# A change to a kernel

A Trainium2 kernel in raw Bass. Each change is traced through the code before it is run; then its result is given, and at the end why.

## The inputs

From the reference program:

~~~python
kernel_name = 'mk_rec_standalone_d1_rec_r8_23d28b'
_drawn_inputs = setup_inputs
def setup_inputs(seed: int=0):
    np.random.seed(seed)
    _w = jnp.asarray
    def _rec_inputs():
        import jax
        import jax.numpy as jnp
        _rk = jax.random.key(seed)
        r_inputs = -0.000611745 + 1.00059 * jax.random.normal(jax.random.fold_in(_rk, 1), (2048, 39, 16), jnp.float32)
        return r_inputs
    r_inputs = _rec_inputs()
    def _L0_rec_setup():
        import jax, jax.numpy as jnp
        import numpy as np
        B, M, K = (512, 39, 16)
        CIN_LAYERS = [128, 128, 128]
        key = jax.random.key(seed)
        ks = jax.random.split(key, 8)
        inputs = jax.random.normal(ks[0], (B, M, K), jnp.float32)
        params = {}
        h = M
        for i, f in enumerate(CIN_LAYERS):
            params[f'W{i}'] = jax.random.normal(ks[1 + 2 * i], (h * M, f), jnp.float32) * 0.05
            params[f'b{i}'] = jnp.zeros((f,), jnp.float32)
            h = f // 2
        out_size = sum((f // 2 for f in CIN_LAYERS))
        params['W_lin'] = jax.random.normal(ks[7], (out_size, 1), jnp.float32) * 0.05
        return {'inputs': inputs, **params}
    _L0_rec_all = _L0_rec_setup()
    _L0_rec_in = {k: v for k, v in _L0_rec_all.items() if k in ('W0', 'b0', 'W1', 'b1', 'W2', 'b2', 'W_lin')}
    del _L0_rec_all
    return {'r_inputs': r_inputs, 'L0_rec_W0': _L0_rec_in['W0'], 'L0_rec_b0': _L0_rec_in['b0'], 'L0_rec_W1': _L0_rec_in['W1'], 'L0_rec_b1': _L0_rec_in['b1'], 'L0_rec_W2': _L0_rec_in['W2'], 'L0_rec_b2': _L0_rec_in['b2'], 'L0_rec_W_lin': _L0_rec_in['W_lin']}
def setup_inputs(seed=0):
    import zlib
    import numpy as np
    out = dict(_drawn_inputs(seed))
    spreads = {'L0_rec_b0': (0.0, 0.1), 'L0_rec_b1': (0.0, 0.1), 'L0_rec_b2': (0.0, 0.458)}
    factors = {}
    for name, (base, spread) in spreads.items():
        noise = np.random.default_rng([zlib.crc32(name.encode()), seed]).standard_normal(out[name].shape)
        drawn = base * np.exp(spread * noise) if base else spread * noise
        out[name] = jnp.asarray(drawn.astype(out[name].dtype))
    for name, factor in factors.items():
        out[name] = (out[name] * factor).astype(out[name].dtype)
    return out
~~~

## The kernel

This version passes the check below.

~~~python
from contextlib import ExitStack
import concourse.bass as bass
from concourse import mybir
F32 = mybir.dt.float32
ALU = mybir.AluOpType
ACT = mybir.ActivationFunctionType
P = 128
QUAD = 32
BANK = 512
def cin_kernel(nc, x, w0, w0_mirror, w1, w2, b0, b1, b2, w_lin, out, dims):
    BATCH, M, K, F = dims
    HALF = F // 2
    NBLK = x.shape[0]
    NB = x.shape[2]
    BB = NB // K
    D = (M + 1) // 2
    DPC = P // M
    C0 = (D - 2) // DPC
    IC = M - QUAD
    ROWS0 = [DPC * M + (IC if c < 2 else 0) for c in range(C0)]
    QPT = P // QUAD
    T = M // QPT
    T2, T1 = T, T + 1
    CHUNKS = [(0, t) for t in range(T)] + [(0, T2)] + [(1, t) for t in range(T)] + [(0, T1)]
    CH = len(CHUNKS)
    ORDER = [CH - 1] + list(range(CH - 1))
    RUNS = [(0, 1), (1, 1), (2, 2), (4, 2), (6, 2), (8, 2), (10, 1), (11, 1), (12, 2), (14, 2), (16, 2), (18, 2)]
    RUN_OF = [n for n, (_, w) in enumerate(RUNS) for _ in range(w)]
    NR = len(RUNS)
    X0_GROUPS = [(0, 1), (1, 2), (2, 4), (4, C0)]
    XB_GROUPS = [(0, 1), (1, 3), (3, 5), (5, T)]
    NH = NB // BANK
    RING = 10
    U = 2
    assert NH == 2 and 2 * CH % RING == 0 and NBLK % U == 0 and HALF == 2 * QUAD and M == QPT * T + 3
    assert D == DPC * C0 + 2 and DPC * M + IC <= P
    STEPS = NBLK // U
    ROT_LOADS = [DPC + 1, DPC + 1, DPC, DPC]
    BC_T1, BC_T2 = len(XB_GROUPS), len(XB_GROUPS) + 1
    BC_LOADS = [QPT] * len(XB_GROUPS) + [1, 2]
    SMALL = 7
    ON_CHIP = range(2, C0)
    WRAP = M + DPC * C0 - 1
    W0_FIRST = (2, 4)
    W0_REST = [(0, 2), (4, C0 + 1)]
    W1_PARTS = [(CH - 1, CH), (0, 5), (5, CH - 1)]
    ORDER_FIRST = [CH - 1, *range(5), *range(T + 2, T + 6), T + 1, T, 5, 6, T + 6, T + 7, 7, 8, T + 8, T + 9]
    GATHERS = 1 + len(ON_CHIP)
    TAIL_RUNS, TAIL = 8, 12
    LAST = NBLK - 1
    assert BATCH == P // QUAD * BANK
    with ExitStack() as ctx:
        def sb(name, shape):
            return ctx.enter_context(nc.sbuf_tensor(name, shape, F32))
        def ps(name, shape):
            return ctx.enter_context(nc.psum_tensor(name, shape, F32))
        def sem(name):
            return ctx.enter_context(nc.semaphore(name))
        w0_sb = sb("w0_sb", [P, C0 + 1, F])
        w1_sb = sb("w1_sb", [P, CH, F])
        w2_sb = sb("w2_sb", [P, CH, HALF])
        bias = sb("bias", [P, 3])
        wl_col = sb("wl_col", [P, 2])
        ones = sb("ones", [P, QUAD])
        x_rep = sb("x_rep", [P, NB])
        x_rot = sb("x_rot", [P, C0, NB])
        x_seed = sb("x_seed", [P, NB])
        x_rep_s = sb("x_rep_s", [P, BANK])
        x_rot_s = sb("x_rot_s", [P, BANK])
        x_bc = sb("x_bc", [P, U, T + 2, NB])
        prev = [[sb(f"prev{l}{a}", [P, NB]) for a in range(2)] for l in (1, 2)]
        prod = sb("prod", [P, RING, NB])
        w0m_sb = prod[:, RING - 1, 0:(C0 + 1) * F].rearrange("p (c f) -> p c f", f=F)
        x_all = prod[:, 0, :]
        distance = prod[:, 1, 0:GATHERS * DPC * M]
        one_hot = prod[:, 2, 0:GATHERS * DPC * M].rearrange("p (n j) -> p n j", n=GATHERS)
        res01 = [sb("res01", [P, NB]), x_seed]
        res2 = sb("res2", [P, BANK])
        sum01 = sb("sum01", [P, BB])
        sum2 = sb("sum2", [P, BB])
        pool = sb("pool", [P, BATCH])
        left2 = sb("left2", [P, NB])
        y_sb = x_seed[:, 0:BANK]
        acc0 = ps("acc0", [P, NH, BANK])
        acc1 = ps("acc1", [P, NH, BANK])
        acc2 = ps("acc2", [P, U, BANK])
        acc_y = ps("acc_y", [P, BANK])
        spare = acc2
        w0_loaded = sem("w0_loaded")
        w0_first_loaded = sem("w0_first_loaded")
        w0_cleared = sem("w0_cleared")
        w0_ready = sem("w0_ready")
        w1_loaded = [sem(f"w1_loaded{n}") for n in range(len(W1_PARTS))]
        x_all_loaded = sem("x_all_loaded")
        distance_ready = sem("distance_ready")
        one_hot_ready = sem("one_hot_ready")
        rep_made = sem("rep_made")
        rep_copied = sem("rep_copied")
        rot_made = sem("rot_made")
        w2_loaded = sem("w2_loaded")
        small_loaded = sem("small_loaded")
        ones_ready = sem("ones_ready")
        split_loaded = sem("split_loaded")
        pairs_asked = sem("pairs_asked")
        rep_loaded = sem("rep_loaded")
        seed_cleared = sem("seed_cleared")
        seed_loaded = sem("seed_loaded")
        seed_spread = sem("seed_spread")
        rot_loaded = [sem(f"rot_loaded{g}") for g in range(len(X0_GROUPS))]
        bc_loaded = [[sem(f"bc_loaded{u}{g}") for g in range(len(XB_GROUPS) + 2)]
                     for u in range(U)]
        prod0_ready = sem("prod0_ready")
        prod_ready = sem("prod_ready")
        chunk_used = sem("chunk_used")
        split_used = sem("split_used")
        left_asked = sem("left_asked")
        acc0_full = sem("acc0_full")
        acc2_full = sem("acc2_full")
        prev_ready = [sem(f"prev{l}_ready") for l in (1, 2)]
        res01_ready = sem("res01_ready")
        res2_ready = sem("res2_ready")
        res2_cleared = sem("res2_cleared")
        sum01_ready = sem("sum01_ready")
        sum2_ready = sem("sum2_ready")
        pooled01 = sem("pooled01")
        pooled2 = sem("pooled2")
        y_ready = sem("y_ready")
        y_copied = sem("y_copied")
        y_stored = sem("y_stored")
        block = ctx.enter_context(nc.Block())
        @block.sync
        def _(sp):
            def rows_of(i, first, ap, col=0):
                base = x[i, first:first + 1, col:NB]
                return bass.AP(tensor=base.tensor, offset=base.offset, ap=ap)
            def load_split(i):
                for h in range(NH):
                    rows = slice(HALF * h, HALF * h + HALF)
                    src = rows_of(i, IC, [[NB, QUAD], [0, 2], [1, BANK]], BANK * h)
                    sp.dma_start(x_rep_s[rows, :], src).then_inc(split_loaded, 16)
                    src = rows_of(i, IC + D - 2, [[NB, QUAD], [NB, 2], [1, BANK]], BANK * h)
                    sp.dma_start(x_rot_s[rows, :], src).then_inc(split_loaded, 16)
            def load_rot(i, g):
                c0, c1 = X0_GROUPS[g]
                for d in range(DPC):
                    src = rows_of(i, DPC * c0 + d, [[NB, M], [DPC * NB, c1 - c0], [1, NB]])
                    sp.dma_start(x_rot[M * d:M * d + M, c0:c1, :], src).then_inc(rot_loaded[g], 16)
                if g < 2:
                    src = x[i, D - 2 + g:D - 2 + g + IC, :]
                    sp.dma_start(x_rot[DPC * M:DPC * M + IC, g, :], src).then_inc(rot_loaded[g], 16)
            def load_pairs(i):
                for r, n in ((0, 48), (48, 48), (96, ROWS0[0] - 96)):
                    sp.dma_start(x_rep[r:r + n, :], x[i, r % M:r % M + n, :]).then_inc(rep_loaded, 16)
                for g in range(len(X0_GROUPS)):
                    load_rot(i, g)
            def load_bc(i, u):
                for g, (t0, t1) in enumerate(XB_GROUPS):
                    for q in range(QPT):
                        src = rows_of(i, QPT * t0 + q, [[0, QUAD], [QPT * NB, t1 - t0], [1, NB]])
                        sp.dma_start(x_bc[QUAD * q:QUAD * q + QUAD, u, t0:t1, :], src).then_inc(bc_loaded[u][g], 16)
                for q in range(2):
                    src = rows_of(i, QPT * T + q, [[0, HALF], [1, NB]])
                    sp.dma_start(x_bc[HALF * q:HALF * q + HALF, u, T2, :], src).then_inc(bc_loaded[u][BC_T2], 16)
                src = rows_of(i, M - 1, [[0, P], [1, NB]])
                sp.dma_start(x_bc[:, u, T1, :], src).then_inc(bc_loaded[u][BC_T1], 16)
            for g in range(2):
                for r0, r1 in ((0, 48), (48, WRAP)):
                    sp.dma_start(x_all[HALF * g + r0:HALF * g + r1, :], x[0, r0:r1, :]).then_inc(x_all_loaded, 16)
            c = slice(*W0_FIRST)
            sp.dma_start(w0_sb[:, c, :], w0[:, c, :]).then_inc(w0_first_loaded, 16)
            sp.dma_start(w0m_sb[:, c, :], w0_mirror[:, c, :]).then_inc(w0_first_loaded, 16)
            for c0, c1 in W0_REST:
                sp.dma_start(w0_sb[:, c0:c1, :], w0[:, c0:c1, :]).then_inc(w0_loaded, 16)
                sp.dma_start(w0m_sb[:, c0:c1, :], w0_mirror[:, c0:c1, :]).then_inc(w0_loaded, 16)
            sp.dma_start(x_rep[DPC * M:DPC * M + IC, :], x[0, 0:IC, :]).then_inc(rep_loaded, 16)
            for g in range(2):
                load_rot(0, g)
            load_split(0)
            for n, (c0, c1) in enumerate(W1_PARTS):
                sp.dma_start(w1_sb[:, c0:c1, :], w1[:, c0:c1, :]).then_inc(w1_loaded[n], 16)
            sp.dma_start(w2_sb[:], w2).then_inc(w2_loaded, 16)
            sp.wait_ge(acc0_full, 1)
            load_split(1)
            load_pairs(1)
            load_bc(1, 1)
            sp.wait_ge(split_used, 2)
            load_split(2)
            sp.wait_ge(acc0_full, 2)
            load_pairs(2)
            sp.wait_ge(prod_ready, 2 * NR)
            load_bc(2, 0)
            sp.wait_ge(split_used, 3)
            load_split(3)
            sp.wait_ge(acc0_full, 3)
            load_pairs(3)
            sp.wait_ge(prod_ready, 4 * NR)
            load_bc(3, 1)
            with sp.Fori(1, STEPS - 1) as j:
                for u in range(U):
                    i = j * U + u
                    sp.wait_ge(split_used, i + 2)
                    load_split(i + 2)
                    sp.wait_ge(acc0_full, i + 2)
                    sp.sem_inc(pairs_asked, 1)
                    load_pairs(i + 2)
                    sp.wait_ge(prod_ready, i * (2 * NR) + 2 * NR)
                    load_bc(i + 2, u)
            sp.wait_ge(y_copied, 1)
            y_rows = x_seed[0:P - QUAD + 1:QUAD, 0:BANK]
            sp.dma_start(out, y_rows).then_inc(y_stored, 16)
            sp.wait_ge(y_stored, 16)
        @block.vector
        def _(dve):
            def seed(t):
                rows = ((0, HALF, T), (HALF, P, T + 1)) if t == T2 else ((0, P, T + 2 if t == T1 else t),)
                for r0, r1, row in rows:
                    nc.vector.stream_shuffle(x_bc[r0:r1, 0, t, :], x_seed[r0:r1, :],
                                             [row] * QUAD).then_inc(seed_spread, 1)
            def product_split(i):
                dve.wait_ge(split_loaded, i * (32 * NH) + 32 * NH)
                nc.vector.tensor_tensor(x_rot_s[:], x_rot_s[:], x_rep_s[:], ALU.mult).then_inc(prod0_ready, 1)
            def product0(c, rot):
                nc.vector.tensor_tensor(x_rot[0:ROWS0[c], c, :], rot, x_rep[0:ROWS0[c], :],
                                        ALU.mult).then_inc(prod0_ready, 1)
            def product0_made(n, rot):
                dve.wait_ge(rot_made, n + 1)
                product0(ON_CHIP[n], rot[0:DPC * M, :, :].rearrange("p h n -> p (h n)"))
            def products0(i):
                dve.wait_ge(rep_loaded, i * (16 * 3) + 16)
                for g, (c0, c1) in enumerate(X0_GROUPS):
                    before = 1 if g < 2 else 0
                    dve.wait_ge(rot_loaded[g], i * (16 * ROT_LOADS[g]) + before * (16 * ROT_LOADS[g]))
                    for c in range(c0, c1):
                        product0(c, x_rot[0:ROWS0[c], c, :])
            def product(layer, n, u, phase=0, order=ORDER):
                pos, w = RUNS[n]
                a, t = CHUNKS[order[pos]]
                s = (phase + pos) % RING
                old, new = prev[layer - 1][a], x_bc[:, u, t, :]
                if layer == 2 and t == T1:
                    k = slice(HALF * u, HALF * u + HALF)
                    mul = nc.vector.tensor_tensor(left2[k, :], old[k, :], new[k, :], ALU.mult)
                elif w == 2:
                    twice = old[:].rearrange("p (o n) -> p o n", o=1).to_broadcast([P, w, NB])
                    mul = nc.vector.tensor_tensor(prod[:, s:s + w, :], twice, x_bc[:, u, t:t + w, :], ALU.mult)
                elif t == T1:
                    for h in range(NH):
                        k, cols = slice(HALF * h, HALF * h + HALF), slice(BANK * h, BANK * h + BANK)
                        mul = nc.vector.tensor_tensor(prod[k, s, cols], old[k, cols], new[k, cols], ALU.mult)
                else:
                    mul = nc.vector.tensor_tensor(prod[:, s, :], old[:], new, ALU.mult)
                mul.then_inc(prod_ready, 1)
            def products1_seeded():
                spread = {0: 1, 1: 2, 2: 4, 3: 6, 7: 8, 8: 10, 10: 12}
                late = {6: (T2,), 7: (5, 6), 9: (7, 8)}
                for n, (pos, w) in enumerate(RUNS):
                    if n in spread:
                        dve.wait_ge(seed_spread, spread[n])
                    if pos in (0, 6):
                        dve.wait_ge(prev_ready[0], 1 if pos == 0 else 2)
                    dve.wait_ge(chunk_used, pos + w)
                    product(1, n, 0, order=ORDER_FIRST)
                    for t in late.get(n, ()):
                        seed(t)
            def products1(i, u, loads, first, phase=0):
                group = {t0: g for g, (t0, _) in enumerate(XB_GROUPS)}
                group[T1], group[T2] = BC_T1, BC_T2
                for n, (pos, w) in enumerate(RUNS):
                    a, t = CHUNKS[ORDER[pos]]
                    if a == 0 and t in group:
                        dve.wait_ge(bc_loaded[u][group[t]], loads * (16 * BC_LOADS[group[t]]))
                    if pos in (0, 11):
                        dve.wait_ge(prev_ready[0], i * 2 + (1 if pos == 0 else 2))
                    dve.wait_ge(chunk_used, first + pos + w)
                    product(1, n, u, phase)
            def products2(i, u, first, part=range(NR)):
                for n in part:
                    pos, w = RUNS[n]
                    if pos in (0, 11):
                        dve.wait_ge(prev_ready[1], i * 2 + (1 if pos == 0 else 2))
                    if pos > 0:
                        dve.wait_ge(chunk_used, first + pos + w)
                    product(2, n, u)
            def channel_sum(total, res):
                return nc.vector.tensor_reduce(total[:], res[:].rearrange("p (k b) -> p b k", b=BB),
                                               mybir.AxisListType.X, ALU.add)
            def channel_sum01(i, a):
                dve.wait_ge(res01_ready, i * 2 + 3)
                dve.wait_ge(pooled01, i + 1)
                channel_sum(sum01, res01[a]).then_inc(sum01_ready, 1)
                dve.wait_ge(sum01_ready, i + 3)
                nc.vector.tensor_scalar(pool[:, bass.ds(i * BB, BB)], sum01[:], wl_col[:, 0:1], None,
                                        ALU.mult).then_inc(pooled01, 1)
            def channel_sum2(i):
                dve.wait_ge(res2_ready, i + 3)
                dve.wait_ge(pooled2, i + 1)
                channel_sum(sum2, res2).then_inc(sum2_ready, 1)
                dve.wait_ge(sum2_ready, i + 2)
                dve.wait_ge(pooled01, i + 2)
                column = pool[:, bass.ds(i * BB, BB)]
                nc.vector.scalar_tensor_tensor(column, sum2[:], wl_col[:, 1:2], column, ALU.mult,
                                               ALU.add).then_inc(pooled2, 1)
            nc.vector.memset(ones[:], 1.0).then_inc(ones_ready, 1)
            nc.vector.memset(res2[:], 0.0).then_inc(res2_cleared, 1)
            dve.sem_inc(sum01_ready, 2)
            dve.sem_inc(sum2_ready, 1)
            dve.sem_inc(pooled01, 1)
            dve.sem_inc(pooled2, 1)
            dve.wait_ge(distance_ready, 2)
            for g in range(2):
                k = slice(HALF * g, HALF * g + HALF)
                nc.vector.tensor_scalar(one_hot[k, :, :].rearrange("p n j -> p (n j)"), distance[k, :],
                                        float(HALF * g), None, ALU.is_equal).then_inc(one_hot_ready, 1)
            dve.wait_ge(w0_first_loaded, 32)
            c = slice(*W0_FIRST)
            nc.vector.tensor_tensor(w0_sb[:, c, :], w0_sb[:, c, :], w0m_sb[:, c, :], ALU.add).then_inc(w0_ready, 1)
            dve.wait_ge(rep_copied, 1)
            product0_made(0, spare)
            product0_made(1, acc1)
            dve.wait_ge(w0_loaded, 64)
            nc.vector.memset(w0m_sb[0:M, 0, :], 0.0).then_inc(w0_cleared, 1)
            dve.wait_ge(w0_cleared, 1)
            for c0, c1 in W0_REST:
                nc.vector.tensor_tensor(w0_sb[:, c0:c1, :], w0_sb[:, c0:c1, :], w0m_sb[:, c0:c1, :],
                                        ALU.add).then_inc(w0_ready, 1)
            product0_made(2, spare)
            dve.wait_ge(seed_loaded, 16 * 2 * QPT)
            seed(T1)
            product0_made(3, acc1)
            dve.wait_ge(rep_loaded, 16)
            for c in range(2):
                dve.wait_ge(rot_loaded[c], 16 * ROT_LOADS[c])
                product0(c, x_rot[0:ROWS0[c], c, :])
            product_split(0)
            for t in range(5):
                seed(t)
            products1_seeded()
            product_split(1)
            products0(1)
            products2(0, 0, CH)
            product_split(2)
            products1(1, 1, 1, 2 * CH)
            products0(2)
            dve.wait_ge(small_loaded, 16 * SMALL)
            channel_sum01(0, 0)
            products2(1, 1, 3 * CH)
            with dve.Fori(1, STEPS - 1) as j:
                for u in range(U):
                    i = j * U + u
                    product_split(i + 1)
                    products1(i, u, j + u, i * (2 * CH))
                    channel_sum2(i - 2)
                    products0(i + 1)
                    channel_sum01(i - 1, 1 - u)
                    products2(i, u, i * (2 * CH) + CH)
            n = (LAST - 1) * (2 * CH)
            product_split(LAST)
            products1(LAST - 1, 0, STEPS - 1, n)
            channel_sum2(LAST - 3)
            products0(LAST)
            channel_sum01(LAST - 2, 1)
            products2(LAST - 1, 0, n + CH, range(TAIL_RUNS))
            products1(LAST, 1, STEPS, n + CH + TAIL, TAIL)
            channel_sum2(LAST - 2)
            products2(LAST - 1, 0, n + 2 * CH, range(TAIL_RUNS, NR))
            channel_sum01(LAST - 1, 0)
            products2(LAST, 1, n + 3 * CH)
            channel_sum2(LAST - 1)
            channel_sum01(LAST, 1)
            channel_sum2(LAST)
            dve.wait_ge(y_ready, 1)
            nc.vector.tensor_copy(y_sb, acc_y[:]).then_inc(y_copied, 1)
        @block.gpsimd
        def _(pool):
            nc.gpsimd.iota(distance[:, 0:DPC * M], [[0, DPC], [-1, M]], base=0, channel_multiplier=1,
                           allow_small_or_imprecise_dtypes=True).then_inc(distance_ready, 1)
            pool.wait_ge(distance_ready, 1)
            nc.gpsimd.iota(distance[:, DPC * M:], [[-DPC, len(ON_CHIP)], [-1, DPC], [-1, M]],
                           base=-DPC * ON_CHIP[0], channel_multiplier=1,
                           allow_small_or_imprecise_dtypes=True).then_inc(distance_ready, 1)
            pool.wait_ge(distance_ready, 2)
            nc.gpsimd.memset(x_seed[:], 0.0).then_inc(seed_cleared, 1)
        @block.tensor
        def _(pe):
            def split(acc, w, rhs, start, stop):
                for h in range(NH):
                    k = slice(HALF * h, HALF * h + HALF)
                    for o in range(2):
                        f = slice(HALF * o, HALF * o + HALF)
                        mm = nc.tensor.matmul(acc[f, h, :], w[k, f], rhs[h], start=start, stop=stop)
                return mm
            def full(acc, w, rhs, start, stop):
                for h in range(NH):
                    mm = nc.tensor.matmul(acc[:, h, :], w, rhs[:, BANK * h:BANK * h + BANK], start=start, stop=stop)
                return mm
            def keep_warm(n):
                for _ in range(n):
                    nc.tensor.matmul(acc_y[:], res2[:, 0:P], res2[:], start=True, stop=True)
            def gather(acc, n):
                for h in range(NH):
                    k = slice(HALF * h, HALF * h + WRAP)
                    mm = nc.tensor.matmul(acc[0:DPC * M, h, :], one_hot[k, n, :], x_all[k, BANK * h:BANK * h + BANK],
                                          start=True, stop=True)
                return mm
            def layer0_first():
                pe.wait_ge(one_hot_ready, 2)
                pe.wait_ge(x_all_loaded, 64)
                gather(acc1, 0).then_inc(rep_made, 1)
                gather(spare, 1).then_inc(rot_made, 1)
                pe.wait_ge(rep_copied, 1)
                gather(acc1, 2).then_inc(rot_made, 1)
                for n, c in enumerate([*ON_CHIP, 0, 1]):
                    pe.wait_ge(w0_ready, 1 if c in range(*W0_FIRST) else 1 + len(W0_REST))
                    pe.wait_ge(prod0_ready, n + 1)
                    full(acc0, w0_sb[0:ROWS0[c], c, :], x_rot[0:ROWS0[c], c, :], n == 0, False)
                    if n < 2:
                        gather([spare, acc1][n], n + 3).then_inc(rot_made, 1)
                pe.wait_ge(prod0_ready, C0 + 1)
                split(acc0, w0_sb[:, C0, :], [x_rot_s[0:HALF, :], x_rot_s[HALF:P, :]],
                      False, True).then_inc(acc0_full, 1)
            def layer0_split(i):
                pe.wait_ge(prod0_ready, i * (C0 + 1) + 1)
                pe.sem_inc(left_asked, 1)
                split(acc0, w0_sb[:, C0, :], [x_rot_s[0:HALF, :], x_rot_s[HALF:P, :]],
                      True, False).then_inc(split_used, 1)
            def layer0(i):
                for c in range(C0):
                    pe.wait_ge(prod0_ready, i * (C0 + 1) + c + 2)
                    k = ROWS0[c]
                    mm = full(acc0, w0_sb[0:k, c, :], x_rot[0:k, c, :], False, c == C0 - 1)
                mm.then_inc(acc0_full, 1)
            def layer1(i, runs, phase=0, ahead=True, order=ORDER, parts=()):
                pe.wait_ge(res01_ready, i * 2 + 1)
                for pos, c in enumerate(order):
                    for n, (c0, c1) in enumerate(parts):
                        if c in range(c0, c1) and not any(k in range(c0, c1) for k in order[:pos]):
                            pe.wait_ge(w1_loaded[n], 16)
                    pe.wait_ge(prod_ready, runs + RUN_OF[pos] + 1)
                    s = (phase + pos) % RING
                    if pos == 0:
                        pe.sem_inc(left_asked, 1)
                        split(acc1, w1_sb[:, c, :], [prod[0:HALF, s, 0:BANK], prod[HALF:P, s, BANK:NB]],
                              True, False).then_inc(chunk_used, 1)
                        if ahead:
                            pe.wait_ge(res01_ready, i * 2 + 2)
                            layer0_split(i + 1)
                    else:
                        full(acc1, w1_sb[:, c, :], prod[:, s, :], False, pos == CH - 1).then_inc(chunk_used, 1)
            def layer2(i, u, runs, part=range(1, CH)):
                if part[0] == 1:
                    pe.wait_ge(res2_ready, i + 1)
                for pos in part:
                    pe.wait_ge(prod_ready, runs + RUN_OF[pos] + 1)
                    for h in range(NH):
                        mm = nc.tensor.matmul(acc2[HALF * h:HALF * h + HALF, u, :], w2_sb[:, ORDER[pos], :],
                                              prod[:, pos % RING, BANK * h:BANK * h + BANK],
                                              start=(pos == 1), stop=False)
                    mm.then_inc(chunk_used, 2 if pos == 1 else 1)
            def layer2_left(blocks=range(U)):
                for u in blocks:
                    k = slice(HALF * u, HALF * u + HALF)
                    for h in range(NH):
                        mm = nc.tensor.matmul(acc2[HALF * h:HALF * h + HALF, u, :], w2_sb[k, CH - 1, :],
                                              left2[k, BANK * h:BANK * h + BANK], start=False, stop=True)
                mm.then_inc(acc2_full, 1)
            pe.sem_inc(chunk_used, RING)
            pe.sem_inc(split_used, 1)
            pe.wait_ge(res2_cleared, 1)
            keep_warm(2)
            layer0_first()
            keep_warm(3)
            layer1(0, 0, ahead=False, order=ORDER_FIRST, parts=W1_PARTS)
            pe.wait_ge(res01_ready, 2)
            layer0_split(1)
            layer0(1)
            pe.wait_ge(w2_loaded, 16)
            layer2(0, 0, NR)
            layer1(1, 2 * NR)
            layer0(2)
            layer2(1, 1, 3 * NR)
            layer2_left()
            with pe.Fori(1, STEPS - 1) as j:
                for u in range(U):
                    i = j * U + u
                    layer1(i, i * (2 * NR))
                    layer0(i + 1)
                    layer2(i, u, i * (2 * NR) + NR)
                layer2_left()
            n = (LAST - 1) * (2 * NR)
            layer1(LAST - 1, n)
            layer0(LAST)
            layer2(LAST - 1, 0, n + NR, range(1, TAIL))
            layer1(LAST, n + NR + TAIL_RUNS, TAIL, ahead=False)
            layer2(LAST - 1, 0, n + 2 * NR, range(TAIL, CH))
            layer2_left([0])
            layer2(LAST, 1, n + 3 * NR)
            layer2_left([1])
            pe.wait_ge(ones_ready, 1)
            pe.wait_ge(pooled2, 1 + NBLK)
            for q in range(P // QUAD):
                mm = nc.tensor.matmul(acc_y[QUAD * q:QUAD * q + QUAD, :], ones[:],
                                      pool[:, BANK * q:BANK * q + BANK], start=True, stop=True)
            mm.then_inc(y_ready, 1)
        @block.scalar
        def _(act):
            def spread(dst, acc, layer):
                src = acc[HALF:P, :, :].rearrange("p h n -> p (h n)")
                for g in range(2):
                    op = nc.scalar.activation(dst[0][HALF * g:HALF * g + HALF, :], src, ACT.Relu,
                                              bias=bias[HALF:P, layer:layer + 1])
                op.then_inc(prev_ready[layer], 1)
                for q in range(QPT):
                    h = HALF + QUAD * ((q + 1) % 2)
                    op = nc.scalar.activation(dst[1][QUAD * q:QUAD * q + QUAD, :],
                                              acc[h:h + QUAD, :, :].rearrange("p h n -> p (h n)"), ACT.Relu,
                                              bias=bias[h:h + QUAD, layer:layer + 1])
                op.then_inc(prev_ready[layer], 1)
            def keep01(acc, layer, a):
                nc.scalar.activation(res01[a][HALF * layer:HALF * layer + HALF, :],
                                     acc[0:HALF, :, :].rearrange("p h n -> p (h n)"), ACT.Relu,
                                     bias=bias[0:HALF, layer:layer + 1]).then_inc(res01_ready, 1)
            def evacuate0(i, a):
                act.wait_ge(acc0_full, i + 1)
                spread(prev[0], acc0, 0)
                act.wait_ge(sum01_ready, i + 1)
                keep01(acc0, 0, a)
            def evacuate1(i, a, used):
                act.wait_ge(chunk_used, used + RING)
                spread(prev[1], acc1, 1)
                keep01(acc1, 1, a)
            def evacuate2(i, u, full):
                act.wait_ge(acc2_full, full)
                act.wait_ge(sum2_ready, i + 1)
                nc.scalar.activation(res2[:], acc2[:, u, :], ACT.Relu, bias=bias[:, 2:3]).then_inc(res2_ready, 1)
            act.wait_ge(res2_cleared, 1)
            nc.scalar.activation(sum2[0:1, 0:1], res2[0:1, 0:1], ACT.Relu)
            act.wait_ge(rep_made, 1)
            nc.scalar.activation(x_rep[0:DPC * M, :], acc1[0:DPC * M, :, :].rearrange("p h n -> p (h n)"),
                                 ACT.Copy).then_inc(rep_copied, 1)
            act.wait_ge(seed_cleared, 1)
            for q in range(QPT):
                base = x[0, q:q + 1, :]
                rows = bass.AP(tensor=base.tensor, offset=base.offset, ap=[[QPT * NB, T], [1, NB]])
                act.dma_start(x_seed[QUAD * q:QUAD * q + T, :], rows).then_inc(seed_loaded, 16)
                act.dma_start(x_seed[QUAD * q + T:QUAD * q + T + 3, :], x[0, QPT * T:M, :]).then_inc(seed_loaded, 16)
            act.dma_start(bias[:, 0:1], b0).then_inc(small_loaded, 16)
            act.dma_start(bias[:, 1:2], b1).then_inc(small_loaded, 16)
            for g in range(2):
                act.dma_start(bias[HALF * g:HALF * g + HALF, 2:3], b2[0:HALF, :]).then_inc(small_loaded, 16)
                act.dma_start(wl_col[HALF * g:HALF * g + HALF, 1:2],
                              w_lin[2 * HALF:3 * HALF, :]).then_inc(small_loaded, 16)
            act.dma_start(wl_col[:, 0:1], w_lin[0:2 * HALF, :]).then_inc(small_loaded, 16)
            act.sem_inc(res01_ready, 1)
            act.sem_inc(res2_ready, 2)
            act.wait_ge(small_loaded, 16 * SMALL)
            evacuate0(0, 0)
            for i in range(U):
                evacuate1(i, i, i * (2 * CH) + CH)
                evacuate0(i + 1, 1 - i)
            with act.Fori(1, STEPS - 1) as j:
                for u in range(U):
                    i = j * U + u
                    evacuate2(i - 2, u, j)
                    evacuate1(i, u, i * (2 * CH) + CH)
                    evacuate0(i + 1, 1 - u)
            n = (LAST - 1) * (2 * CH)
            evacuate2(LAST - 3, 0, STEPS - 1)
            evacuate1(LAST - 1, 0, n + CH)
            evacuate0(LAST, 1)
            evacuate2(LAST - 2, 1, STEPS - 1)
            act.wait_ge(prod_ready, (LAST - 1) * (2 * NR) + 3 * NR)
            evacuate1(LAST, 1, n + 2 * CH + TAIL)
            evacuate2(LAST - 1, 0, STEPS)
            evacuate2(LAST, 1, STEPS + 1)
def kernel(r_inputs, L0_rec_W0, L0_rec_b0, L0_rec_W1, L0_rec_b1, L0_rec_W2, L0_rec_b2, L0_rec_W_lin):
    import numpy as np
    import concourse.bacc as bacc
    from concourse.bass_utils import run_bass_kernel_spmd
    x, W0, W1, W2 = (np.asarray(a) for a in (r_inputs, L0_rec_W0, L0_rec_W1, L0_rec_W2))
    BATCH, M, K = x.shape
    F = W0.shape[1]
    H = F // 2
    BB = 1024 // K
    D = (M + 1) // 2
    xb = x.reshape(BATCH // BB, BB, M, K).transpose(0, 2, 3, 1).reshape(BATCH // BB, M, K * BB)
    xb = np.concatenate([xb, xb[:, 0:D - 1]], axis=1)
    C0, IC = 6, M - 32
    c, p = np.meshgrid(np.arange(C0), np.arange(128), indexing="ij")
    extra = (p >= 3 * M) & (c < 2) & (p < 3 * M + IC)
    d, i = np.where(extra, D - 2 + c, 3 * c + np.minimum(p // M, 2)), p % M
    split = np.arange(128) % 64
    d = np.concatenate([d, D - 2 + split[None] % 2]).T
    i = np.concatenate([i, IC + split[None] // 2]).T
    W0 = W0.reshape(M, M, F)
    w0, w0_mirror = W0[i, (i + d) % M], W0[(i + d) % M, i]
    T = M // 4
    chunks = [(0, t) for t in range(T + 1)] + [(1, t) for t in range(T)] + [(0, T + 1)]
    q, r = np.divmod(np.arange(128), 32)
    h = np.stack([32 * ((q + a) % 2) + r for a, _ in chunks], axis=1)
    m = np.stack([4 * t + q if t < T else 4 * T + q // 2 if t == T else 0 * q + M - 1 for _, t in chunks], axis=1)
    w1, w2 = W1[h * M + m], W2[h * M + m][:, :, 0:H]
    ins = {"x": xb, "w0": w0, "w0_mirror": w0_mirror, "w1": w1, "w2": w2,
           "b0": np.asarray(L0_rec_b0).reshape(F, 1), "b1": np.asarray(L0_rec_b1).reshape(F, 1),
           "b2": np.asarray(L0_rec_b2).reshape(F, 1), "w_lin": np.asarray(L0_rec_W_lin)}
    nc = bacc.Bacc("TRN2", target_bir_lowering=False, num_devices=1, dynamic_dma_scratch_size=1024)
    arrays, args = {}, []
    for name, v in ins.items():
        arrays[name] = np.ascontiguousarray(v)
        args.append(nc.dram_tensor(name, v.shape, mybir.dt.from_np(v.dtype), kind="ExternalInput").ap())
    args.append(nc.dram_tensor("out", (4, BATCH // 4), F32, kind="ExternalOutput").ap())
    cin_kernel(nc, *args, (BATCH, M, K, F))
    r = run_bass_kernel_spmd(nc, [arrays], core_ids=[0])
    return r.results[0]["out"].reshape(BATCH, 1)
~~~

## The check

Each version is built for the chip and then run in the instruction-level simulator with its race detector on. The run must end, and the outputs must be finite and agree with the reference within bounds. A version can fail by a data race, a semaphore race, a deadlock, NaN or inf, wrong values, a read of memory that it has not written, or a refusal by the build. The simulator fills memory that was never written with NaN and refuses most reads of bytes that still belong to an earlier tile. The race detector takes semaphore waits and drains, with what follows from them, as order. Queue order serves between TensorE's matmuls and transposes, except in the row-tile case below; on another engine it does not order a compute instruction's write after an earlier compute instruction's read, whatever the distance. It also counts as data races, when nothing orders them, two engines on one PSUM bank and 32-partition quadrant, reads included; two matmuls from different row tiles of one tiling mode into one bank and quadrant; and two Pool instructions in which different Q7 cores both read or both write the same 16 partitions, the cores being counted from each operand's start partition. A wait on an engine's compute instruction covers its earlier compute instructions. Most reads of SBUF or PSUM bytes last written under another tensor's name are refused, padding included.

## Change 1, to the kernel above

~~~diff
--- before.py
+++ after.py
@@ -39,16 +39,21 @@
     BC_T1, BC_T2 = len(XB_GROUPS), len(XB_GROUPS) + 1
     BC_LOADS = [QPT] * len(XB_GROUPS) + [1, 2]
     SMALL = 7
-    ON_CHIP = range(2, C0)
+    ON_CHIP = range(2, C0 - 1)
+    BY_DMA = [0, 1, C0 - 1]
+    LATE_GROUP = len(X0_GROUPS) - 1
     WRAP = M + DPC * C0 - 1
     W0_FIRST = (2, 4)
     W0_REST = [(0, 2), (4, C0 + 1)]
-    W1_PARTS = [(CH - 1, CH), (0, 5), (5, CH - 1)]
-    ORDER_FIRST = [CH - 1, *range(5), *range(T + 2, T + 6), T + 1, T, 5, 6, T + 6, T + 7, 7, 8, T + 8, T + 9]
+    W1_PARTS = [(0, 5), (5, CH)]
+    SEEDED = 5
+    ORDER_FIRST = [*range(5), *range(T + 1, T + 6), 5, 6, T + 6, T + 7, 7, 8, T + 8, T + 9, T, CH - 1]
+    RUNS_FIRST = [(0, 1), (1, 2), (3, 2), (5, 2), (7, 2), (9, 1), (10, 2), (12, 2), (14, 2), (16, 2), (18, 1), (19, 1)]
+    RUN_OF_FIRST = [n for n, (_, w) in enumerate(RUNS_FIRST) for _ in range(w)]
     GATHERS = 1 + len(ON_CHIP)
     TAIL_RUNS, TAIL = 8, 12
     LAST = NBLK - 1
-    assert BATCH == P // QUAD * BANK
+    assert BATCH == P // QUAD * BANK and len(RUNS_FIRST) == NR
     with ExitStack() as ctx:
         def sb(name, shape):
             return ctx.enter_context(nc.sbuf_tensor(name, shape, F32))
@@ -84,8 +89,9 @@
         acc0 = ps("acc0", [P, NH, BANK])
         acc1 = ps("acc1", [P, NH, BANK])
         acc2 = ps("acc2", [P, U, BANK])
-        acc_y = ps("acc_y", [P, BANK])
-        spare = acc2
+        acc_s = ps("acc_s", [P, NH, BANK])
+        acc_y = acc_s[:, 0, :]
+        made_in = [acc2, acc_s, acc1]
         w0_loaded = sem("w0_loaded")
         w0_first_loaded = sem("w0_first_loaded")
         w0_cleared = sem("w0_cleared")
@@ -111,6 +117,9 @@
                      for u in range(U)]
         prod0_ready = sem("prod0_ready")
         prod_ready = sem("prod_ready")
+        half_ready = sem("half_ready")
+        low_ready = [sem(f"low_ready{h}") for h in range(NH)]
+        high_ready = sem("high_ready")
         chunk_used = sem("chunk_used")
         split_used = sem("split_used")
         left_asked = sem("left_asked")
@@ -175,6 +184,9 @@
             sp.dma_start(x_rep[DPC * M:DPC * M + IC, :], x[0, 0:IC, :]).then_inc(rep_loaded, 16)
             for g in range(2):
                 load_rot(0, g)
+            for d in range(DPC):
+                src = x[0, DPC * (C0 - 1) + d:DPC * (C0 - 1) + d + M, :]
+                sp.dma_start(x_rot[M * d:M * d + M, C0 - 1, :], src).then_inc(rot_loaded[LATE_GROUP], 16)
             load_split(0)
             for n, (c0, c1) in enumerate(W1_PARTS):
                 sp.dma_start(w1_sb[:, c0:c1, :], w1[:, c0:c1, :]).then_inc(w1_loaded[n], 16)
@@ -228,12 +240,12 @@
             def products0(i):
                 dve.wait_ge(rep_loaded, i * (16 * 3) + 16)
                 for g, (c0, c1) in enumerate(X0_GROUPS):
-                    before = 1 if g < 2 else 0
+                    before = 1 if g < 2 or g == LATE_GROUP else 0
                     dve.wait_ge(rot_loaded[g], i * (16 * ROT_LOADS[g]) + before * (16 * ROT_LOADS[g]))
                     for c in range(c0, c1):
                         product0(c, x_rot[0:ROWS0[c], c, :])
-            def product(layer, n, u, phase=0, order=ORDER):
-                pos, w = RUNS[n]
+            def product(layer, n, u, phase=0, order=ORDER, runs=RUNS):
+                pos, w = runs[n]
                 a, t = CHUNKS[order[pos]]
                 s = (phase + pos) % RING
                 old, new = prev[layer - 1][a], x_bc[:, u, t, :]
@@ -251,16 +263,23 @@
                     mul = nc.vector.tensor_tensor(prod[:, s, :], old[:], new, ALU.mult)
                 mul.then_inc(prod_ready, 1)
             def products1_seeded():
-                spread = {0: 1, 1: 2, 2: 4, 3: 6, 7: 8, 8: 10, 10: 12}
-                late = {6: (T2,), 7: (5, 6), 9: (7, 8)}
-                for n, (pos, w) in enumerate(RUNS):
+                seeds = {3: (5,), 4: (6,), 6: (7,), 7: (8,), 9: (T2,), 10: (T1,)}
+                spread = {1: 3, 2: 5, 6: 7, 8: 9, 10: 11, 11: 12}
+                for h in range(NH):
+                    cols = slice(BANK * h, BANK * h + BANK)
+                    dve.wait_ge(low_ready[h], 1)
+                    dve.wait_ge(high_ready, h + 1)
+                    nc.vector.tensor_tensor(prod[:, 0, cols], prev[0][0][:, cols], x_bc[:, 0, 0, cols],
+                                            ALU.mult).then_inc([half_ready, prod_ready][h], 1)
+                for n in range(1, NR):
+                    pos, w = RUNS_FIRST[n]
                     if n in spread:
                         dve.wait_ge(seed_spread, spread[n])
-                    if pos in (0, 6):
-                        dve.wait_ge(prev_ready[0], 1 if pos == 0 else 2)
+                    if n == 3:
+                        dve.wait_ge(prev_ready[0], 2)
                     dve.wait_ge(chunk_used, pos + w)
-                    product(1, n, 0, order=ORDER_FIRST)
-                    for t in late.get(n, ()):
+                    product(1, n, 0, order=ORDER_FIRST, runs=RUNS_FIRST)
+                    for t in seeds.get(n, ()):
                         seed(t)
             def products1(i, u, loads, first, phase=0):
                 group = {t0: g for g, (t0, _) in enumerate(XB_GROUPS)}
@@ -315,25 +334,28 @@
             c = slice(*W0_FIRST)
             nc.vector.tensor_tensor(w0_sb[:, c, :], w0_sb[:, c, :], w0m_sb[:, c, :], ALU.add).then_inc(w0_ready, 1)
             dve.wait_ge(rep_copied, 1)
-            product0_made(0, spare)
-            product0_made(1, acc1)
+            for n in range(len(ON_CHIP)):
+                product0_made(n, made_in[n])
             dve.wait_ge(w0_loaded, 64)
             nc.vector.memset(w0m_sb[0:M, 0, :], 0.0).then_inc(w0_cleared, 1)
             dve.wait_ge(w0_cleared, 1)
             for c0, c1 in W0_REST:
                 nc.vector.tensor_tensor(w0_sb[:, c0:c1, :], w0_sb[:, c0:c1, :], w0m_sb[:, c0:c1, :],
                                         ALU.add).then_inc(w0_ready, 1)
-            product0_made(2, spare)
-            dve.wait_ge(seed_loaded, 16 * 2 * QPT)
-            seed(T1)
-            product0_made(3, acc1)
             dve.wait_ge(rep_loaded, 16)
             for c in range(2):
                 dve.wait_ge(rot_loaded[c], 16 * ROT_LOADS[c])
                 product0(c, x_rot[0:ROWS0[c], c, :])
+            dve.wait_ge(rot_loaded[LATE_GROUP], 16 * DPC)
+            product0(C0 - 1, x_rot[0:ROWS0[C0 - 1], C0 - 1, :])
             product_split(0)
-            for t in range(5):
+            dve.wait_ge(seed_loaded, 16 * 2 * QPT)
+            for t in range(SEEDED):
                 seed(t)
+            dve.wait_ge(small_loaded, 16 * SMALL)
+            dve.wait_ge(acc0_full, 1)
+            nc.vector.tensor_scalar(prev[0][0][HALF:P, 0:BANK], acc0[HALF:P, 0, :], bias[HALF:P, 0:1], 0.0,
+                                    ALU.add, ALU.max).then_inc(high_ready, 1)
             products1_seeded()
             product_split(1)
             products0(1)
@@ -341,7 +363,6 @@
             product_split(2)
             products1(1, 1, 1, 2 * CH)
             products0(2)
-            dve.wait_ge(small_loaded, 16 * SMALL)
             channel_sum01(0, 0)
             products2(1, 1, 3 * CH)
             with dve.Fori(1, STEPS - 1) as j:
@@ -393,9 +414,9 @@
                 for h in range(NH):
                     mm = nc.tensor.matmul(acc[:, h, :], w, rhs[:, BANK * h:BANK * h + BANK], start=start, stop=stop)
                 return mm
-            def keep_warm(n):
+            def keep_warm(n, cols=BANK):
                 for _ in range(n):
-                    nc.tensor.matmul(acc_y[:], res2[:, 0:P], res2[:], start=True, stop=True)
+                    nc.tensor.matmul(acc_y[:, 0:cols], res2[:, 0:P], res2[:, 0:cols], start=True, stop=True)
             def gather(acc, n):
                 for h in range(NH):
                     k = slice(HALF * h, HALF * h + WRAP)
@@ -406,15 +427,14 @@
                 pe.wait_ge(one_hot_ready, 2)
                 pe.wait_ge(x_all_loaded, 64)
                 gather(acc1, 0).then_inc(rep_made, 1)
-                gather(spare, 1).then_inc(rot_made, 1)
-                pe.wait_ge(rep_copied, 1)
-                gather(acc1, 2).then_inc(rot_made, 1)
-                for n, c in enumerate([*ON_CHIP, 0, 1]):
+                for n in range(len(ON_CHIP)):
+                    if n == len(ON_CHIP) - 1:
+                        pe.wait_ge(rep_copied, 1)
+                    gather(made_in[n], n + 1).then_inc(rot_made, 1)
+                for n, c in enumerate([*ON_CHIP, *BY_DMA]):
                     pe.wait_ge(w0_ready, 1 if c in range(*W0_FIRST) else 1 + len(W0_REST))
                     pe.wait_ge(prod0_ready, n + 1)
                     full(acc0, w0_sb[0:ROWS0[c], c, :], x_rot[0:ROWS0[c], c, :], n == 0, False)
-                    if n < 2:
-                        gather([spare, acc1][n], n + 3).then_inc(rot_made, 1)
                 pe.wait_ge(prod0_ready, C0 + 1)
                 split(acc0, w0_sb[:, C0, :], [x_rot_s[0:HALF, :], x_rot_s[HALF:P, :]],
                       False, True).then_inc(acc0_full, 1)
@@ -429,12 +449,30 @@
                     k = ROWS0[c]
                     mm = full(acc0, w0_sb[0:k, c, :], x_rot[0:k, c, :], False, c == C0 - 1)
                 mm.then_inc(acc0_full, 1)
-            def layer1(i, runs, phase=0, ahead=True, order=ORDER, parts=()):
+            def layer1_first():
+                pe.wait_ge(res01_ready, 1)
+                pe.wait_ge(w1_loaded[0], 16)
+                pe.wait_ge(half_ready, 1)
+                c = ORDER_FIRST[0]
+                nc.tensor.matmul(acc1[:, 0, :], w1_sb[:, c, :], prod[:, 0, 0:BANK], start=True, stop=False)
+                pe.wait_ge(prod_ready, 1)
+                nc.tensor.matmul(acc1[:, 1, :], w1_sb[:, c, :], prod[:, 0, BANK:NB], start=True,
+                                 stop=False).then_inc(chunk_used, 1)
+                for pos in range(1, CH):
+                    c = ORDER_FIRST[pos]
+                    if c == W1_PARTS[1][0] or pos == SEEDED:
+                        pe.wait_ge(w1_loaded[1], 16)
+                    pe.wait_ge(prod_ready, RUN_OF_FIRST[pos] + 1)
+                    s = pos % RING
+                    if pos < CH - 1:
+                        full(acc1, w1_sb[:, c, :], prod[:, s, :], False, False).then_inc(chunk_used, 1)
+                    else:
+                        pe.sem_inc(left_asked, 1)
+                        split(acc1, w1_sb[:, c, :], [prod[0:HALF, s, 0:BANK], prod[HALF:P, s, BANK:NB]],
+                              False, True).then_inc(chunk_used, 1)
+            def layer1(i, runs, phase=0, ahead=True):
                 pe.wait_ge(res01_ready, i * 2 + 1)
-                for pos, c in enumerate(order):
-                    for n, (c0, c1) in enumerate(parts):
-                        if c in range(c0, c1) and not any(k in range(c0, c1) for k in order[:pos]):
-                            pe.wait_ge(w1_loaded[n], 16)
+                for pos, c in enumerate(ORDER):
                     pe.wait_ge(prod_ready, runs + RUN_OF[pos] + 1)
                     s = (phase + pos) % RING
                     if pos == 0:
@@ -467,9 +505,10 @@
             pe.sem_inc(split_used, 1)
             pe.wait_ge(res2_cleared, 1)
             keep_warm(2)
+            keep_warm(1, BANK // 2)
             layer0_first()
-            keep_warm(3)
-            layer1(0, 0, ahead=False, order=ORDER_FIRST, parts=W1_PARTS)
+            keep_warm(1)
+            layer1_first()
             pe.wait_ge(res01_ready, 2)
             layer0_split(1)
             layer0(1)
@@ -509,6 +548,8 @@
                     op = nc.scalar.activation(dst[0][HALF * g:HALF * g + HALF, :], src, ACT.Relu,
                                               bias=bias[HALF:P, layer:layer + 1])
                 op.then_inc(prev_ready[layer], 1)
+                spread_turned(dst, acc, layer)
+            def spread_turned(dst, acc, layer):
                 for q in range(QPT):
                     h = HALF + QUAD * ((q + 1) % 2)
                     op = nc.scalar.activation(dst[1][QUAD * q:QUAD * q + QUAD, :],
@@ -524,6 +565,17 @@
                 spread(prev[0], acc0, 0)
                 act.wait_ge(sum01_ready, i + 1)
                 keep01(acc0, 0, a)
+            def evacuate0_first():
+                act.wait_ge(acc0_full, 1)
+                for h in range(NH):
+                    nc.scalar.activation(prev[0][0][0:HALF, BANK * h:BANK * h + BANK], acc0[HALF:P, h, :], ACT.Relu,
+                                         bias=bias[HALF:P, 0:1]).then_inc(low_ready[h], 1)
+                nc.scalar.activation(prev[0][0][HALF:P, BANK:NB], acc0[HALF:P, 1, :], ACT.Relu,
+                                     bias=bias[HALF:P, 0:1]).then_inc(high_ready, 1)
+                act.sem_inc(prev_ready[0], 1)
+                spread_turned(prev[0], acc0, 0)
+                act.wait_ge(sum01_ready, 1)
+                keep01(acc0, 0, 0)
             def evacuate1(i, a, used):
                 act.wait_ge(chunk_used, used + RING)
                 spread(prev[1], acc1, 1)
@@ -534,15 +586,15 @@
                 nc.scalar.activation(res2[:], acc2[:, u, :], ACT.Relu, bias=bias[:, 2:3]).then_inc(res2_ready, 1)
             act.wait_ge(res2_cleared, 1)
             nc.scalar.activation(sum2[0:1, 0:1], res2[0:1, 0:1], ACT.Relu)
-            act.wait_ge(rep_made, 1)
-            nc.scalar.activation(x_rep[0:DPC * M, :], acc1[0:DPC * M, :, :].rearrange("p h n -> p (h n)"),
-                                 ACT.Copy).then_inc(rep_copied, 1)
             act.wait_ge(seed_cleared, 1)
             for q in range(QPT):
                 base = x[0, q:q + 1, :]
                 rows = bass.AP(tensor=base.tensor, offset=base.offset, ap=[[QPT * NB, T], [1, NB]])
                 act.dma_start(x_seed[QUAD * q:QUAD * q + T, :], rows).then_inc(seed_loaded, 16)
                 act.dma_start(x_seed[QUAD * q + T:QUAD * q + T + 3, :], x[0, QPT * T:M, :]).then_inc(seed_loaded, 16)
+            act.wait_ge(rep_made, 1)
+            nc.scalar.activation(x_rep[0:DPC * M, :], acc1[0:DPC * M, :, :].rearrange("p h n -> p (h n)"),
+                                 ACT.Copy).then_inc(rep_copied, 1)
             act.dma_start(bias[:, 0:1], b0).then_inc(small_loaded, 16)
             act.dma_start(bias[:, 1:2], b1).then_inc(small_loaded, 16)
             for g in range(2):
@@ -553,7 +605,7 @@
             act.sem_inc(res01_ready, 1)
             act.sem_inc(res2_ready, 2)
             act.wait_ge(small_loaded, 16 * SMALL)
-            evacuate0(0, 0)
+            evacuate0_first()
             for i in range(U):
                 evacuate1(i, i, i * (2 * CH) + CH)
                 evacuate0(i + 1, 1 - i)
~~~

### Trace

1. The hunks, in diff order:
   - Constants: `ON_CHIP` becomes chunks 2..4, `BY_DMA` is [0,1,5], and `LATE_GROUP` is 3. `W1_PARTS` now has two parts; `ORDER_FIRST` changes and `RUNS_FIRST` is new. `GATHERS` falls to 4.
   - PSUM: `acc_y` becomes bank 0 of a two-bank `acc_s`. `made_in` is [acc2, acc_s, acc1].
   - Semaphores: `half_ready`, `low_ready[0..1]`, `high_ready`.
   - sync: three extra DMAs into `x_rot[:, 5, :]`, on `rot_loaded[3]`.
   - vector: `products0` counts, `product(runs=)`, a rewritten `products1_seeded`, a reordered prologue, and a `tensor_scalar` reading `acc0`. The `small_loaded` wait moves earlier.
   - tensor: `keep_warm(cols)`, fewer gathers, `layer1_first`, and a simplified `layer1`.
   - scalar: `spread_turned`, `evacuate0_first`, and the `x_rep` copy moved after the seed DMAs.

2. Constants: M=39, T=9, CH=20, C0=6, NR=12. `ORDER_FIRST` = [0..4, 10..14, 5, 6, 15, 16, 7, 8, 17, 18, 9, 19], which is all 20 chunks. `RUNS_FIRST` widths are 1+2+2+2+2+1+2+2+2+2+1+1 = 20 in 12 runs, so `prod_ready` still gains 12. The run at 7 uses slots 7,8, the run at 9 uses slot 9, and the run at 10 uses slots 0,1, so no run crosses the ring end. Each pair shares one `a` and has consecutive `t`: (10,11) is t 0,1; (15,16) is t 5,6. Closed.

3. PSUM: four tensors of two 2 KiB banks make 8 banks, or 16 KiB per partition, exactly the size the Trainium skill gives on its PSUM page. The total fits.

4. Gathers: `GATHERS * DPC * M` = 4·117 = 468 columns, and the one-hot indices used are 0..3. PE writes acc1, acc2 and acc_s, waits `rep_copied`, then writes acc1 again. Does `keep_warm(1)` overwrite `acc_s` bank 0 while the vector engine still reads it? `pe.wait_ge(prod0_ready, C0 + 1)` in `layer0_first` comes before it and covers that read. Closed.

5. Late DMA: rows 15+d to 54+d of x, at most row 56 of 58, are in bounds. `rot_loaded[3]` receives 48 for block 0, then 48 per block. `products0(i)` waits i·48+48, so 96 at i=1, 144 at i=2, and 1536 at i=31. The first product of chunk 5 waits `16 * DPC` = 48. The counts agree. `prod0_ready` gets three on-chip products, then chunks 0, 1, 5, then the split: 7 = C0+1, matching PE's order `[*ON_CHIP, *BY_DMA]`.

6. Seeds: t=0..4 give `seed_spread` 5. Run 3 then gives t=5 (6), run 4 t=6 (7), run 6 t=7 (8), run 7 t=8 (9), run 9 T2 (11), run 10 T1 (12). The waits {1:3, 2:5, 6:7, 8:9, 10:11, 11:12} match each first use. Run 0 has no such wait. It relies on `high_ready`, whose vector-engine increment comes after the five seeds; that is taken up in step 9.

7. Weights and the moved split: `c == W1_PARTS[1][0]` (5) or `pos == SEEDED` makes PE wait for part 1 at position 5, chunk 10, before any chunk ≥ 5. The last position does the 64-row split with start=False on acc1. Its halves go to different banks, and chunk 0 opened both banks with start=True. `evacuate1(0)` waits for 20+10 = 30 of `chunk_used`, reached only after that split. Closed.

8. The new evacuation of acc0. The vector engine runs
   `dve.wait_ge(acc0_full, 1)` and then
   `nc.vector.tensor_scalar(prev[0][0][HALF:P, 0:BANK], acc0[HALF:P, 0, :], bias[HALF:P, 0:1], 0.0, ...)`.
   The operands are legal: one PSUM input, fp32, starts at partition 64, SBUF output. The scalar engine runs
   `act.wait_ge(acc0_full, 1)` and then, at h=0, `nc.scalar.activation(prev[0][0][0:HALF, 0:BANK], acc0[HALF:P, 0, :], ...)`.
   The two reads are of partitions 64..127, bank 0 of acc0, i.e. the same bank and quadrants 2 and 3. The destinations are disjoint, but does anything order the two reads? ACT's last waits before its read are `small_loaded` and `acc0_full`, DVE's last are the same, and the earlier waits of both cover only work before these two instructions. `low_ready` is awaited by DVE only after its `tensor_scalar` has been issued, and `high_ready` is never awaited by ACT. Both engines are released by the same PE increment. The Trainium skill's PSUM page says that ScalarE-read with VectorE-read on one bank × quadrant collides, and the check counts reads as well. No line orders this pair. It is a PSUM bank conflict on every schedule.
   `spread_turned(prev[0], acc0, 0)` adds another: it reads `acc0[64:96]` and `acc0[96:128]` over both banks, and ACT still holds no wait on the vector read.

9. `high_ready` is incremented once by DVE (the `tensor_scalar`) and once by ACT (columns 512..1023 of the upper half). `dve.wait_ge(high_ready, h + 1)` at h=0 asks for 1. Can ACT's increment meet it? ACT's third activation needs nothing from DVE beyond `acc0_full`, so it can come first in principle. Then the wait proves neither the DVE write of `prev[0][0][64:128, 0:512]` nor the seeds. That is a semaphore race as well, met at a wait later than the two reads of step 8. At h=1 the value 2 needs both, which is sound.

10. Remaining places. `prev_ready[0]` gets `sem_inc` 1 and then 1 from `spread_turned`; the only wait in block 0 is for 2, which needs the activation. PE overwrites acc0 in `layer0_split(1)` after `res01_ready` 2 (ACT), and after `half_ready`, which follows the DVE read. The new position of the `x_rep` copy delays `rep_copied` behind `seed_cleared`, which comes from gpsimd and waits on no vector work, so no cycle forms.

11. Weighing: ring, counts, seeds, weights and PSUM space hold. The unordered ScalarE and VectorE reads of acc0 bank 0, partitions 64..127, come first and do not depend on timing for a detector that goes by waits. The ambiguous `high_ready` wait of 1 ranks second. The forecast is a data race by PSUM bank conflict.

Verdict before the run: it fails with a data race (chance of passing: 4 in 100).

### Result

The version failed with a data race.

~~~text
PsumBankConflict: PSUM bank conflict (core 0): Activation READ(acc0) and the earlier DVE READ(acc0) both use PSUM bank 0, partitions 64-95, and nothing orders them: the earlier instruction is DVE instruction #21 and engine Activation is only synchronized with DVE instructions through #15.
Prior Instruction I-572 : DVE TensorScalarPtr wait:S[acc0_full]>=1 out=[dt.float32@prev10_set+65536:[[1024, 64], [1, 512]]] in=[dt.float32@acc0_set+65536:[[1024, 64], [1, 512]], dt.float32@bias_set+192:[[3, 64], [1, 1]], 0] op0=AluOpType.add reverse0=False op1=AluOpType.max reverse1=False apply_transpose=False is_tensor_scalar_addr=False is_scalar_tensor_tensor=False is_tensor_tensor_scan=False negate_second_output=False  update:S[high_ready]++1
Current Instruction I-2364 : ACT Activation wait:S[acc0_full]>=1 out=[dt.float32@prev10_set:[[1024, 64], [1, 512]]] in=[dt.float32@acc0_set+65536:[[1024, 64], [1, 512]], dt.float32@bias_set+192:[[3, 64], [1, 1]], 1, 0] func=ActivationFunctionType.Relu  update:S[low_ready0]++1
~~~

## Trying a fix

Step 8 found it: I-572 is the VectorE `tensor_scalar` (DVE #21), I-2364 ScalarE's h=0 activation, synchronized with DVE only through #15. The repair must separate all their `acc0` accesses, `spread_turned` included, and end step 9's ambiguous `high_ready` wait. Using opposite banks first preserves the shared evacuation.

~~~diff
--- before.py
+++ after.py
@@ -269,5 +269,5 @@
                     cols = slice(BANK * h, BANK * h + BANK)
                     dve.wait_ge(low_ready[h], 1)
-                    dve.wait_ge(high_ready, h + 1)
+                    dve.wait_ge(high_ready, 1)
                     nc.vector.tensor_tensor(prod[:, 0, cols], prev[0][0][:, cols], x_bc[:, 0, 0, cols],
                                             ALU.mult).then_inc([half_ready, prod_ready][h], 1)
@@ -355,5 +355,5 @@
             dve.wait_ge(small_loaded, 16 * SMALL)
             dve.wait_ge(acc0_full, 1)
-            nc.vector.tensor_scalar(prev[0][0][HALF:P, 0:BANK], acc0[HALF:P, 0, :], bias[HALF:P, 0:1], 0.0,
+            nc.vector.tensor_scalar(prev[0][0][HALF:P, BANK:NB], acc0[HALF:P, 1, :], bias[HALF:P, 0:1], 0.0,
                                     ALU.add, ALU.max).then_inc(high_ready, 1)
             products1_seeded()
@@ -568,9 +568,11 @@
             def evacuate0_first():
                 act.wait_ge(acc0_full, 1)
-                for h in range(NH):
-                    nc.scalar.activation(prev[0][0][0:HALF, BANK * h:BANK * h + BANK], acc0[HALF:P, h, :], ACT.Relu,
-                                         bias=bias[HALF:P, 0:1]).then_inc(low_ready[h], 1)
-                nc.scalar.activation(prev[0][0][HALF:P, BANK:NB], acc0[HALF:P, 1, :], ACT.Relu,
-                                     bias=bias[HALF:P, 0:1]).then_inc(high_ready, 1)
+                nc.scalar.activation(prev[0][0][0:HALF, 0:BANK], acc0[HALF:P, 0, :], ACT.Relu,
+                                     bias=bias[HALF:P, 0:1])
+                nc.scalar.activation(prev[0][0][HALF:P, 0:BANK], acc0[HALF:P, 0, :], ACT.Relu,
+                                     bias=bias[HALF:P, 0:1]).then_inc(low_ready[0], 1)
+                act.wait_ge(high_ready, 1)
+                nc.scalar.activation(prev[0][0][0:HALF, BANK:NB], acc0[HALF:P, 1, :], ACT.Relu,
+                                     bias=bias[HALF:P, 0:1]).then_inc(low_ready[1], 1)
                 act.sem_inc(prev_ready[0], 1)
                 spread_turned(prev[0], acc0, 0)
~~~

ScalarE stays in bank 0 until `high_ready` reaches 1, which only the VectorE read of bank 1 now supplies; `spread_turned` follows that wait. The same count covers the five seeds, and `low_ready[0]` covers both ScalarE writes of half 0. No cycle forms, because the VectorE producer needs only `acc0_full`, `small_loaded` and earlier work. The four destination quarters stay covered. What remains is a second fault in the rewritten prologue hidden by this one; the recount finds none. Chance of passing: 86 in 100.

The patched version passed the check.

The run confirms that the patched version passes the check; it was not run on a chip. The patch cures the fault: ScalarE reads bank 0 while VectorE reads bank 1, and every later ScalarE read of bank 1 follows the wait. Both engines still share the evacuation. Given up is the overlap of ScalarE's bank 1 reads with the VectorE read. The hunk on `high_ready` was not tested alone.

## Why change 1 failed

The check's rule decides: two engines on one PSUM bank and 32-partition quadrant need an order, reads included. Before the change only ScalarE read `acc0`.

A run on a chip could go wrong too: the Trainium skill's PSUM page measured such paired reads raising `PSUM_COLLISION` on 20 of 20 executes, status 1004, with mostly wrong data. Nothing keeps these reads from overlapping.

The trace in hindsight. Step 8 decided it: it named both instructions, bank 0, the quadrants and the missing wait.

Recounted, these hold: 20 chunks in 12 runs, `seed_spread` 5 to 12, `rot_loaded[3]` 48 per block, and `chunk_used` 30 for `evacuate1`.

The second fault, `high_ready` at 1 being met by either engine, was shown by no run. The patched version does not have it: only VectorE increments `high_ready`, after the five seeds, and only ScalarE increments the two `low_ready` semaphores.

The pass of the patched version, which keeps the rings, runs and late DMA, settles the conclusions of steps 2 to 7 for the check, not for the chip. Step 5 gives the row range one too far: the slice `x[0, DPC * (C0 - 1) + d:DPC * (C0 - 1) + d + M, :]` ends before row 54+d, so its last row is 53+d, at most index 55 of the indices 0 to 57, and the load is in bounds as the step concludes.

To carry over. When a change lets a second engine use a PSUM tensor, for instance by splitting an evacuation between ScalarE and VectorE, list bank and 32-partition quadrant for every read and write of each engine, and require for each pair on different engines a different bank, a different quadrant or an order by waits. A wait of both engines on the same increment does not order them against each other, and disjoint SBUF destinations do not help.
